# A change to a kernel

A Trainium2 kernel in raw Bass. Each change is traced through the code before it is run; then its result is given, and at the end why.

## The inputs

From the reference program:

~~~python
kernel_name = 'mk_gnn_resnorm_d1_gnn_r32_07c37c'
_drawn_inputs = setup_inputs
def setup_inputs(seed: int=0):
    np.random.seed(seed)
    _w = jnp.asarray
    def _rec_inputs():
        import jax
        import jax.numpy as jnp
        _gk = jax.random.key(seed)
        x = -0.000202 + 1 * jax.random.normal(jax.random.fold_in(_gk, 1), (50000, 128), jnp.float32)
        src = jax.random.randint(jax.random.fold_in(_gk, 2), (25000,), 0, 50000, jnp.int32)
        dst = jnp.minimum((50000 * jax.random.uniform(jax.random.fold_in(_gk, 3), (25000,)) ** 2.0).astype(jnp.int32), 49999)
        _o = jnp.argsort(dst, stable=True)
        src = src[_o]
        dst = dst[_o]
        return (x, src, dst)
    x, src, dst = _rec_inputs()
    def _L0_gnn_setup():
        import jax, jax.numpy as jnp
        import numpy as np
        N, E, D, H = (50000, 25000, 128, 4)
        DH = D // H
        BN_EPS = 1e-05
        key = jax.random.key(seed)
        ks = jax.random.split(key, 16)
        s = 0.02
        inp = {'x': jax.random.normal(ks[0], (N, D), dtype=jnp.float32), 'edge_index': jax.random.randint(ks[1], (2, E), 0, N, dtype=jnp.int64), 'Wk': jax.random.normal(ks[2], (D, D), dtype=jnp.float32) * s, 'bk': jnp.zeros((D,), jnp.float32), 'Wm': jax.random.normal(ks[3], (D, D), dtype=jnp.float32) * s, 'bm': jnp.zeros((D,), jnp.float32), 'Wq': jax.random.normal(ks[4], (D, D), dtype=jnp.float32) * s, 'bq': jnp.zeros((D,), jnp.float32), 'W1': jax.random.normal(ks[5], (D, D), dtype=jnp.float32) * s, 'b1': jnp.zeros((D,), jnp.float32), 'gamma': jnp.ones((D,), jnp.float32), 'beta': jnp.zeros((D,), jnp.float32), 'W2': jax.random.normal(ks[6], (D, D), dtype=jnp.float32) * s, 'b2': jnp.zeros((D,), jnp.float32)}
        return inp
    _L0_gnn_all = _L0_gnn_setup()
    _L0_gnn_in = {k: v for k, v in _L0_gnn_all.items() if k in ('Wk', 'bk', 'Wm', 'bm', 'Wq', 'bq', 'W1', 'b1', 'gamma', 'beta', 'W2', 'b2')}
    del _L0_gnn_all
    return {'x': x, 'src': src, 'dst': dst, 'L0_gnn_Wk': _L0_gnn_in['Wk'], 'L0_gnn_bk': _L0_gnn_in['bk'], 'L0_gnn_Wm': _L0_gnn_in['Wm'], 'L0_gnn_bm': _L0_gnn_in['bm'], 'L0_gnn_Wq': _L0_gnn_in['Wq'], 'L0_gnn_bq': _L0_gnn_in['bq'], 'L0_gnn_W1': _L0_gnn_in['W1'], 'L0_gnn_b1': _L0_gnn_in['b1'], 'L0_gnn_gamma': _L0_gnn_in['gamma'], 'L0_gnn_beta': _L0_gnn_in['beta'], 'L0_gnn_W2': _L0_gnn_in['W2'], 'L0_gnn_b2': _L0_gnn_in['b2']}
def setup_inputs(seed=0):
    import zlib
    import numpy as np
    out = dict(_drawn_inputs(seed))
    spreads = {'L0_gnn_bk': (0.0, 0.8),
     'L0_gnn_bm': (0.0, 0.1),
     'L0_gnn_bq': (0.0, 0.8),
     'L0_gnn_b1': (0.0, 0.8),
     'L0_gnn_gamma': (1.0, 0.547),
     'L0_gnn_beta': (0.0, 0.503),
     'L0_gnn_b2': (0.0, 0.1)}
    factors = {'L0_gnn_Wk': 8.0, 'L0_gnn_Wq': 8.0}
    for name, (base, spread) in spreads.items():
        noise = np.random.default_rng([zlib.crc32(name.encode()), seed]).standard_normal(out[name].shape)
        drawn = base * np.exp(spread * noise) if base else spread * noise
        out[name] = jnp.asarray(drawn.astype(out[name].dtype))
    for name, factor in factors.items():
        out[name] = (out[name] * factor).astype(out[name].dtype)
    return out
~~~

## The kernel

This version passes the check below. Parts that the changes do not touch are left out, as marked.

~~~python
import math
from contextlib import ExitStack
import concourse.bass as bass
from concourse import mybir
F32 = mybir.dt.float32
BF16 = mybir.dt.bfloat16
I32 = mybir.dt.int32
U16 = mybir.dt.uint16
ALU = mybir.AluOpType
ACT = mybir.ActivationFunctionType
AX = mybir.AxisListType
N = 50000
E = 25000
D = 128
H = 4
DH = D // H
EPS = 1e-5
P = 128
TILES = -(-E // P)
U = 7
GROUPS = TILES // U
PAIRS = GROUPS // 2
GW = U * P
ROWS = TILES * P
SORT = 256
SR = TILES // 2
LP = E // SORT
NPP = 390
CN = 13
CHUNKS = NPP // CN
RINGD = 6
CW = CN * D
TAIL = N - P * NPP
LOW = -1.0e30
SKIP = 100000
HALF = N // 2
def build(nc, x, src, dst, Wk, bk, Wm, bm, Wq, bq, W1, b1, gamma, beta, W2, b2, y, DEBUG=None):
    ctx = ExitStack()
    with ctx:
        def sb(name, shape, dt=F32):
            return ctx.enter_context(nc.sbuf_tensor(name, shape, dt))
        def sem(name):
            return ctx.enter_context(nc.semaphore(name))
        xdst_d = nc.dram_tensor("xdst_d", [GROUPS, P, GW], F32).ap()
        scores_d = nc.dram_tensor("scores_d", [ROWS, H], F32).ap()
        alpha_d = nc.dram_tensor("alpha_d", [ROWS, H], F32).ap()
        same_d = nc.dram_tensor("same_d", [P * SORT], BF16).ap()
# ... lines 48 to 51 left out
        wk, wq, wm, w1, w2 = (sb(n, [P, D]) for n in ("wk", "wq", "wm", "w1", "w2"))
# ... lines 53 to 60 left out
        big = sb("big", [P, ROWS])
# ... lines 62 to 66 left out
        rows = sb("rows", [P, 2, GW])
        ringA = sb("ringA", [P, 2, GW])
        ringB = sb("ringB", [P, 2, GW])
        flags = sb("flags", [P, 2, GW + 2], BF16)
        small = sb("small", [P, 2, U * H])
        sc = sb("sc", [P, TILES * H])
        gs = sb("gs", [P, H, TILES])
# ... lines 74 to 76 left out
        lnst = sb("lnst", [P, RINGD, CN * 6])
        lnsm = sb("lnsm", [P, RINGD, 8, CN])
        room = sb("room", [P, RINGD * CW])
        used = [0]
        def take(n):
            used[0] += n
            assert used[0] <= RINGD * CW
            return room[:, used[0] - n:used[0]]
# ... lines 85 to 99 left out
        xin = [room[:, i * CW:(i + 1) * CW] for i in range(RINGD)]
        PS = [ctx.enter_context(nc.psum_tensor(f"ps{i}", [P, 1024], F32)) for i in range(4)]
        pace = {n: sem(f"pace_{n}") for n in ("sp", "pool", "act", "dve", "pe")}
# ... lines 103 to 107 left out
        dve_step, act_step, pe_step, pool_step = sem("dve_step"), sem("act_step"), sem("pe_step"), sem("pool_step")
# ... lines 109 to 136 left out
        weights_ready = sem("weights_ready")
        a_out = [sem(f"a_out{h}") for h in range(2)]
        alpha_in = sem("alpha_in")
        f_in = [sem(f"f_in{h}") for h in range(2)]
        o_made = sem("o_made")
        o_turned = sem("o_turned")
        run_sums = sem("run_sums")
        h_made = sem("h_made")
        h_kept = sem("h_kept")
# ... lines 146 to 152 left out
        d_in = [sem(f"d_in{i}") for i in range(RINGD)]
        d_out = [sem(f"d_out{i}") for i in range(RINGD)]
        d_added, d_var, d_sd, d_scale, d_done = (sem(f"d_{n}") for n in ("added", "var", "sd", "scale", "done"))
        tail_in, tail_out = sem("tail_in"), sem("tail_out")
        e_in = [sem(f"e_in{h}") for h in range(2)]
        e_relu, e_made, e_read, e_var, e_sd, e_scale, e_done = (
            sem(f"e_{n}") for n in ("relu", "made", "read", "var", "sd", "scale", "done"))
        e_out = [sem(f"e_out{h}") for h in range(2)]
        def hold(eng, name, s, value):
            if isinstance(value, int):
                if value > 0:
                    eng.wait_ge(s, value)
            else:
                eng.wait_ge(s, value)
                eng.sem_inc(pace[name], 1)
        class Steps:
            def __init__(self, eng, name, s):
                self.eng, self.name, self.sem, self.n, self.local = eng, name, s, 0, 0
            def __call__(self, ins):
                ins.then_inc(self.sem, 1)
                self.local += 1
            def skip(self, n):
                self.eng.sem_inc(self.sem, n)
                self.local += n
            def settle(self):
                hold(self.eng, self.name, self.sem, self.n + self.local)
            def loop(self, eng, first, last, body):
                self.n, self.local = self.n + self.local, 0
                start = self.n
                body(first)
                self.settle()
                once = self.local
                self.local = 0
                with eng.Fori(first + 1, last) as i:
                    self.n = start + once + (i - (first + 1)) * once
                    body(i)
                    self.settle()
                    assert self.local == once, (self.local, once)
                self.n, self.local = start + (last - first) * once, 0
        def group(t, g):
            return t[:, bass.ds(g * GW, GW)]
        block = ctx.enter_context(nc.Block())
        @block.sync
        def _(sp):
# ... lines 197 to 210 left out
            def save(i):
                for h in range(2):
                    hold(sp, "sp", kd_in[h], (i + 1) * 16 * U)
                    sp.dma_start(xdst_d[bass.ds(2 * i + h, 1), :, :].rearrange("o p n -> (o p) n"),
                                 rows[:, h, :]).then_inc(kd_saved[h], 16)
            save(0)
            with sp.Fori(1, PAIRS) as i:
                save(i)
            sp.wait_ge(s_kept, GROUPS)
            sp.dma_start(scores_d.rearrange("(p t) h -> p (t h)", p=P), sc[:, :]).then_inc(scores_out, 16)
            for h in range(2):
                sp.wait_ge(a_out[h], 16 * U * PAIRS)
            sp.dma_start(sc[:, :], alpha_d.rearrange("(p t) h -> p (t h)", p=P)).then_inc(alpha_in, 16)
            sp.wait_ge(marks_out, 16)
            def load_marks(i):
                for h in range(2):
                    g = 2 * i + h
                    hold(sp, "sp", h_kept, g - 1)
                    sp.dma_start(flags[:, h, 0:GW + 1],
                                 same_d[bass.ds(g * GW, GW + 1)].partition_broadcast(P)).then_inc(f_in[h], 16)
            load_marks(0)
            with sp.Fori(1, PAIRS) as i:
                load_marks(i)
            xv = x[0:P * NPP, :].rearrange("(p n) d -> p (n d)", p=P)
            sp.wait_ge(weights_ready, 2)
            def dense(i):
                for k in range(RINGD):
                    hold(sp, "sp", d_out[k], i * 16)
                    sp.dma_start(xin[k], xv[:, bass.ds((RINGD * i + k) * CW, CW)]).then_inc(d_in[k], 16)
            dense(0)
            with sp.Fori(1, CHUNKS // RINGD) as i:
                dense(i)
            sp.wait_ge(d_out[0], 16 * (CHUNKS // RINGD))
            sp.dma_start(xin[0][0:TAIL, 0:D], x[P * NPP:N, :]).then_inc(tail_in, 16)
            def load_rows(i):
                for h in range(2):
                    g = 2 * i + h
                    hold(sp, "sp", e_done, g - 1)
                    sp.dma_start(ringB[:, h, :],
                                 xdst_d[bass.ds(g, 1), :, :].rearrange("o p n -> (o p) n")).then_inc(e_in[h], 16)
            for h in range(2):
                sp.wait_ge(kd_saved[h], 16 * PAIRS)
            load_rows(0)
            with sp.Fori(1, PAIRS) as i:
                load_rows(i)
            for k in range(RINGD):
                sp.wait_ge(d_out[k], 16 * (CHUNKS // RINGD))
            sp.wait_ge(tail_out, 16)
            for h in range(2):
                sp.wait_ge(e_out[h], 16 * U * PAIRS)
        @block.gpsimd
        def _(pool):
# ... lines 263 to 294 left out
            def ahead(index, i, h, extra=None):
                g = 2 * i + h
                step(pool.tensor_copy(stage[:, h, :], index[:, bass.ds(g * U, U)]))
                if extra is not None:
                    step(pool.tensor_copy(small[:, h, :], extra[:, bass.ds(g * U * H, U * H)]))
                step.settle()
            def gather(i, h, table, index, out, width, done):
                ahead(index, i, h)
                for k in range(U):
                    pool.indirect_dma_start(
                        out=out[:, h, k * width:(k + 1) * width], out_offset=None, in_=table,
                        in_offset=bass.IndirectOffsetOnAxis(ap=stage[:, h, k:k + 1], axis=0)).then_inc(done[h], 16)
            pool.wait_ge(indexed, 1)
            def keys(i):
                for h in range(2):
                    hold(pool, "pool", kd_turned, 2 * i + h - 1)
                    hold(pool, "pool", kd_saved[h], i * 16)
                    gather(i, h, x[:, :], dst_i, rows, D, kd_in)
            step.loop(pool, 0, PAIRS, keys)
            pool.wait_ge(kd_turned, GROUPS)
            for h in range(2):
                pool.wait_ge(kd_saved[h], 16 * PAIRS)
            def scores(i):
                for h in range(2):
                    hold(pool, "pool", qs_turned, 2 * i + h - 1)
                    gather(i, h, x[:, :], src_i, rows, D, qs_in)
# ... lines 321 to 324 left out
            def by_src(i):
                for h in range(2):
                    hold(pool, "pool", g_kept, 2 * i + h - 1)
                    gather(i, h, scores_d[:, :], row_i, small, H, g_in)
# ... lines 329 to 331 left out
            def to_dst(i):
                for h in range(2):
                    hold(pool, "pool", a_out[h], i * 16 * U)
                    ahead(row_i, i, h, gsf)
                    for k in range(U):
                        pool.indirect_dma_start(
                            out=alpha_d[:, :], out_offset=bass.IndirectOffsetOnAxis(ap=stage[:, h, k:k + 1], axis=0),
                            in_=small[:, h, k * H:(k + 1) * H], in_offset=None).then_inc(a_out[h], 16)
# ... lines 340 to 343 left out
            def weigh(i):
                for h in range(2):
                    g = 2 * i + h
                    hold(pool, "pool", o_turned, g - 1)
                    pool.tensor_tensor(ringA[:, h, :].rearrange("p (n d) -> p n d", d=DH),
                                       group(big, g).rearrange("p (n d) -> p n d", d=DH),
                                       sc[:, bass.ds(g * U * H, U * H)].unsqueeze(2).to_broadcast([P, U * H, DH]),
                                       ALU.mult).then_inc(o_made, 1)
# ... lines 352 to 355 left out
            def add(i):
                for k in range(RINGD):
                    hold(pool, "pool", d_in[k], (i + 1) * 16)
                    v = xin[k].rearrange("p (n d) -> p n d", d=D)
                    pool.tensor_tensor(v, v, rest[:, :].unsqueeze(1).to_broadcast([P, CN, D]),
                                       ALU.add).then_inc(d_added, 1)
# ... lines 362 to 364 left out
            pool.wait_ge(tail_in, 16)
            pool.tensor_tensor(xin[0][0:TAIL, 0:D], xin[0][0:TAIL, 0:D], rest[0:TAIL, :], ALU.add).then_inc(d_added, 1)
            for k in range(RINGD):
                pool.wait_ge(d_out[k], 16 * (CHUNKS // RINGD))
            pool.wait_ge(tail_out, 16)
            def finals(i):
                for h in range(2):
                    hold(pool, "pool", e_out[h], i * 16 * U)
                    ahead(out_i, i, h)
                    hold(pool, "pool", e_done, 2 * i + h + 1)
                    for k in range(U):
                        pool.indirect_dma_start(
                            out=y[:, :], out_offset=bass.IndirectOffsetOnAxis(ap=stage[:, h, k:k + 1], axis=0),
                            in_=rows[:, h, k * D:(k + 1) * D], in_offset=None,
                            bounds_check=N - 1, oob_is_err=False).then_inc(e_out[h], 16)
            step.loop(pool, 0, PAIRS, finals)
        @block.scalar
        def _(act):
            step = Steps(act, "act", act_step)
            act.wait_ge(biases_in, 16 * 7)
            def keys(i):
                for h in range(2):
                    g = 2 * i + h
                    hold(act, "act", kd_turned, g + 1)
                    hold(act, "act", k_made, g - 1)
                    act.activation(ringA[:, h, :], PS[0][:, 0:GW], ACT.Identity).then_inc(kx_ready, 1)
                    hold(act, "act", k_made, g + 1)
                    act.activation(group(big, g), PS[1][:, 0:GW], ACT.Identity, bias=bkc[:, 0:1]).then_inc(k_kept, 1)
            keys(0)
            with act.Fori(1, PAIRS) as i:
                keys(i)
            act.wait_ge(k_made, GROUPS)
            def scores(i):
                for h in range(2):
                    g = 2 * i + h
                    hold(act, "act", qs_turned, g + 1)
                    hold(act, "act", m_made, g - 1)
                    act.activation(ringA[:, h, :], PS[0][:, 0:GW], ACT.Identity).then_inc(qx_ready, 1)
            scores(0)
            with act.Fori(1, PAIRS) as i:
# ... lines 405 to 407 left out
            def square(i):
                for h in range(2):
                    g = 2 * i + h
                    hold(act, "act", h_kept, g + 1)
                    step.settle()
                    step(act.activation(rows[:, h, :], group(big, g), ACT.Square,
                                        accum_out=sums[:, 1, bass.ds(g, 1)]))
                    act.sem_inc(pace["act"], 1)
# ... lines 416 to 421 left out
            act.activation(bn[:, 8:9], bn[:, 7:8], ACT.Relu).then_inc(bn_rest, 1)
            def normalise(n, k, p, data, out, done):
                for j in range(n):
                    ins = act.activation(out[0:p, j * D:(j + 1) * D], data[0:p, j * D:(j + 1) * D], ACT.Identity,
                                         bias=lnsm[0:p, k, 6, j:j + 1], scale=lnsm[0:p, k, 5, j:j + 1])
                ins.then_inc(done, 1)
            def root(n, k, p, sd):
                act.activation(lnsm[0:p, k, 4, 0:n], lnsm[0:p, k, 3, 0:n], ACT.Sqrt, scale=1.0 / D,
                               bias=epsc[0:p, 0:1]).then_inc(sd, 1)
            yv = y[0:P * NPP, :].rearrange("(p n) d -> p (n d)", p=P)
            def store(c, k):
                hold(act, "act", d_scale, c + 1)
                normalise(CN, k, P, xin[k], xin[k], d_done)
                hold(act, "act", d_done, c + 1)
                act.dma_start(yv[:, bass.ds(c * CW, CW)], xin[k]).then_inc(d_out[k], 16)
            def dense(i):
                for k in range(RINGD):
                    c = RINGD * i + k
                    hold(act, "act", d_var, c + 1)
                    root(CN, k, P, d_sd)
                    if not isinstance(c, int) or c > 0:
                        store(c - 1, (k - 1) % RINGD)
            dense(0)
            with act.Fori(1, CHUNKS // RINGD) as i:
                dense(i)
            store(CHUNKS - 1, RINGD - 1)
            act.wait_ge(d_var, CHUNKS + 1)
            root(1, 0, TAIL, d_sd)
            act.wait_ge(d_scale, CHUNKS + 1)
            normalise(1, 0, TAIL, xin[0], xin[0], d_done)
            act.wait_ge(d_done, CHUNKS + 1)
            act.dma_start(y[P * NPP:N, :], xin[0][0:TAIL, 0:D]).then_inc(tail_out, 16)
            def relu(g, h):
                hold(act, "act", e_made, g - 1)
                act.activation(ringA[:, h, :], group(big, g), ACT.Relu, bias=bn[:, 7:8],
                               scale=bn[:, 5:6]).then_inc(e_relu, 1)
            def edge_root(g, h):
                hold(act, "act", e_var, g + 1)
                root(U, h, P, e_sd)
            def final(g, h, scattered):
                hold(act, "act", e_scale, g + 1)
                hold(act, "act", e_out[h], scattered * 16 * U)
                normalise(U, h, P, ringB[:, h, :], rows[:, h, :], e_done)
            relu(0, 0)
            relu(1, 1)
            edge_root(0, 0)
            with act.Fori(1, PAIRS) as i:
                for h in range(2):
                    g = 2 * i + h
                    relu(g, h)
                    edge_root(g - 1, 1 - h)
                    final(g - 2, h, i - 1)
            edge_root(GROUPS - 1, 1)
            final(GROUPS - 2, 0, PAIRS - 1)
            final(GROUPS - 1, 1, PAIRS - 1)
        @block.vector
        def _(dve):
            step = Steps(dve, "dve", dve_step)
            def two(view, w):
                return view.rearrange("p (n two s) -> p n two s", two=2, s=w)
            def exchange(a, b, w):
                ia, ib = two(a, w), two(b, w)
                step.settle()
                step(dve.tensor_tensor(ib[:, :, 0, :], ia[:, :, 0, :], ia[:, :, 1, :], ALU.min))
                step(dve.tensor_tensor(ib[:, :, 1, :], ia[:, :, 0, :], ia[:, :, 1, :], ALU.max))
                return b, a
            def mirror(a, b, w):
                ia, ib = two(a, w), two(b, w)
                step.settle()
                step(dve.tensor_tensor(ib[:, :, 0, :], ia[:, :, 0, :], ia[:, :, 1, ::-1], ALU.min))
                step(dve.tensor_tensor(ib[:, :, 1, :], ia[:, :, 0, ::-1], ia[:, :, 1, :], ALU.max))
                return b, a
            def sign(a, b, col):
                step.settle()
                step(dve.tensor_scalar(b, a, signs[:, col:col + 1], None, ALU.mult))
                return b, a
# ... lines 498 to 538 left out
            def high(values, tmp1, tmp2, out):
                step.settle()
                step(dve.tensor_scalar(tmp1, values, float(HALF), None, ALU.is_ge))
                step(dve.tensor_scalar(tmp2, values, 2.0, -float(2 * HALF + 32767), ALU.mult, ALU.add))
                step.settle()
                step(dve.tensor_tensor(tmp1, tmp1, tmp2, ALU.mult))
                step.settle()
                step(dve.tensor_scalar(tmp2, values, -1.0, float(HALF + 32895), ALU.mult, ALU.add))
                step.settle()
                step(dve.tensor_tensor(out, tmp1, tmp2, ALU.add))
# ... lines 549 to 561 left out
            def mark(same, n):
                dve.sem_inc(sorted_keys, 1)
                step(dve.tensor_tensor(same[:, 1:SORT], key1[:, 1:SORT], key1[:, 0:SORT - 1], ALU.is_equal))
                dve.wait_ge(shifted, 2 * n + 1)
                step(dve.tensor_tensor(same[:, 0:1], key1[:, 0:1], PS[0][:, 0:1], ALU.is_equal))
                step.settle()
                dve.sem_inc(marks, 1)
                dve.wait_ge(shifted, 2 * n + 2)
                rows_ = P if n == 0 else SR
                step(dve.tensor_copy(same[0:rows_, SORT:SORT + 1], PS[0][0:rows_, 2:3]))
                step.settle()
# ... lines 573 to 657 left out
            def take_scores(i):
                for h in range(2):
                    g = 2 * i + h
                    hold(dve, "dve", g_in[h], (i + 1) * 16 * U)
                    dve.tensor_copy(gs[:, :, bass.ds(g * U, U)],
                                    small[:, h, :].rearrange("p (t h) -> p h t", h=H)).then_inc(g_kept, 1)
# ... lines 664 to 667 left out
            K = H + 1
# ... lines 669 to 704 left out
            def forward(count, data, mask, start, op0, op1, whole):
                step.settle()
                for j in range(count):
                    step(dve.tensor_tensor_scan(fwds[j], mask, data[j], start, op0, op1))
                cross(count, False, lambda j: fwds[j][:, SORT - 1:SORT], whole, start, op0, op1)
                for j in range(count):
                    step(dve.tensor_tensor_scan(fwds[j], mask, data[j], carry[0:SR, j:j + 1], op0, op1))
                step.settle()
            def backward(count, whole):
                for j in range(count):
                    step(dve.scalar_tensor_tensor(fwds[j], sn_, 0.0, fwds[j], ALU.is_equal, ALU.mult))
                step.settle()
                for j in range(count):
                    step(dve.tensor_tensor_scan(bwds[j][:, ::-1], sn_[:, ::-1], fwds[j][:, ::-1], 0.0,
                                                ALU.mult, ALU.add))
                cross(count, True, lambda j: bwds[j][:, 0:1], whole, 0.0, ALU.mult, ALU.add)
                for j in range(count):
                    step(dve.tensor_tensor_scan(bwds[j][:, ::-1], sn_[:, ::-1], fwds[j][:, ::-1],
                                                carry[0:SR, j:j + 1], ALU.mult, ALU.add))
                step.settle()
# ... lines 725 to 752 left out
            def scan(g, h, i):
                hold(dve, "dve", o_turned, g + 1)
                hold(dve, "dve", f_in[h], i * 16)
                hold(dve, "dve", h_made, g - 1)
                hold(dve, "dve", run_sums, g)
                first = isinstance(g, int) and g == 0
                dve.tensor_tensor_scan(ringB[:, h, :], flags[:, h, 0:GW], PS[0][:, 0:GW],
                                       0.0 if first else ringB[:, 1 - h, GW - 1:GW],
                                       ALU.mult, ALU.add).then_inc(run_sums, 1)
            def keep(g, h):
                hold(dve, "dve", h_made, g + 1)
                dve.scalar_tensor_tensor(group(big, g), flags[:, h, 1:GW + 1], 0.0, PS[1][:, 0:GW],
                                         ALU.is_equal, ALU.mult,
                                         accum_out=sums[:, 0, bass.ds(g, 1)]).then_inc(h_kept, 1)
            scan(0, 0, 1)
            with dve.Fori(1, PAIRS) as i:
                for h in range(2):
                    g = 2 * i + h
                    keep(g - 2, h)
                    scan(g - 1, 1 - h, i + h)
            scan(GROUPS - 1, 1, PAIRS)
            keep(GROUPS - 2, 0)
            keep(GROUPS - 1, 1)
            dve.wait_ge(squares, 1)
            dve.wait_ge(h_kept, GROUPS)
            step(dve.tensor_reduce(bn[:, 0:2], sums[:, :, :], AX.X, ALU.add))
            step.settle()
# ... lines 780 to 798 left out
            step.settle()
            dve.sem_inc(rest_ready, 1)
            def moments(n, k, p, data, var):
                s = lnst[0:p, k, 0:6 * n].rearrange("p (n s) -> p n s", s=6)
                q = lnsm[0:p, k]
                for j in range(n):
                    step(dve.bn_stats(lnst[0:p, k, 6 * j:6 * j + 6], data[0:p, j * D:(j + 1) * D]))
                step.settle()
                step(dve.tensor_tensor(q[:, 0, 0:n], s[:, :, 1], s[:, :, 4], ALU.add))
                step(dve.tensor_tensor(q[:, 1, 0:n], s[:, :, 1], s[:, :, 4], ALU.subtract))
                step(dve.tensor_tensor(q[:, 2, 0:n], s[:, :, 2], s[:, :, 5], ALU.add))
                step.settle()
                step(dve.tensor_tensor(q[:, 1, 0:n], q[:, 1, 0:n], q[:, 1, 0:n], ALU.mult))
                step.settle()
                dve.scalar_tensor_tensor(q[:, 3, 0:n], q[:, 1, 0:n], D / 4.0, q[:, 2, 0:n],
                                         ALU.mult, ALU.add).then_inc(var, 1)
            def factors(n, k, p, ready):
                q = lnsm[0:p, k]
                step(dve.reciprocal(q[:, 5, 0:n], q[:, 4, 0:n]))
                step.settle()
                dve.scalar_tensor_tensor(q[:, 6, 0:n], q[:, 0, 0:n], -0.5, q[:, 5, 0:n],
                                         ALU.mult, ALU.mult).then_inc(ready, 1)
            def dense(i):
                for k in range(RINGD):
                    c = RINGD * i + k
                    hold(dve, "dve", d_added, c + 1)
                    hold(dve, "dve", d_done, c - RINGD + 1)
                    moments(CN, k, P, xin[k], d_var)
                    if isinstance(c, int) and c == 0:
                        step.skip(1)
                    else:
                        hold(dve, "dve", d_sd, c)
                        factors(CN, (k - 1) % RINGD, P, d_scale)
            step.loop(dve, 0, CHUNKS // RINGD, dense)
            dve.wait_ge(d_sd, CHUNKS)
            factors(CN, RINGD - 1, P, d_scale)
            dve.wait_ge(d_added, CHUNKS + 1)
            dve.wait_ge(d_done, CHUNKS)
            moments(1, 0, TAIL, xin[0], d_var)
            dve.wait_ge(d_sd, CHUNKS + 1)
            factors(1, 0, TAIL, d_scale)
            dve.wait_ge(d_done, CHUNKS + 1)
            def edges(i):
                for h in range(2):
                    g = 2 * i + h
                    if isinstance(g, int) and g == 0:
                        step.skip(1)
                    else:
                        hold(dve, "dve", e_sd, g)
                        factors(U, 1 - h, P, e_scale)
                    hold(dve, "dve", e_in[h], (i + 1) * 16)
                    z = ringB[:, h, :]
                    zv = z.rearrange("p (n d) -> p n d", d=D)
                    step(dve.tensor_tensor(zv, zv, b2r[:, :].unsqueeze(1).to_broadcast([P, U, D]), ALU.add))
                    step.settle()
                    hold(dve, "dve", e_made, g + 1)
                    dve.tensor_tensor(z, z, PS[h][:, 0:GW], ALU.add).then_inc(e_read, 1)
                    hold(dve, "dve", e_read, g + 1)
                    hold(dve, "dve", e_done, g - 1)
                    moments(U, h, P, z, e_var)
            step.loop(dve, 0, PAIRS, edges)
            dve.wait_ge(e_sd, GROUPS)
            factors(U, 1, P, e_scale)
        @block.tensor
        def _(pe):
            pe.wait_ge(consts, 1)
            def wide(out, w, data):
                pe.matmul(out[:, 0:512], w[:, :], data[:, 0:512], start=True, stop=True)
                return pe.matmul(out[:, 512:GW], w[:, :], data[:, 512:GW], start=True, stop=True)
            def flip(out, data):
                for k in range(U):
                    last = pe.transpose(out[:, k * P:(k + 1) * P], data[:, k * P:(k + 1) * P], ident[:, :])
                return last
            def after_sort(n):
                pe.wait_ge(sorted_keys, n + 1)
                if n:
                    pe.wait_ge(kx_ready, GROUPS)
                    pe.wait_ge(k_kept, GROUPS)
                pe.matmul(PS[0][:, 0:1], down[:, :], key1[:, SORT - 1:SORT], start=True, stop=True).then_inc(shifted, 1)
                pe.wait_ge(marks, 2 * n + 1)
# ... lines 879 to 892 left out
            def keys(i):
                for h in range(2):
                    g = 2 * i + h
                    hold(pe, "pe", kd_in[h], (i + 1) * 16 * U)
                    hold(pe, "pe", kx_ready, g)
                    flip(PS[0], rows[:, h, :]).then_inc(kd_turned, 1)
                    hold(pe, "pe", kx_ready, g + 1)
                    hold(pe, "pe", k_kept, g)
                    wide(PS[1], wk, ringA[:, h, :]).then_inc(k_made, 1)
            keys(0)
            with pe.Fori(1, PAIRS) as i:
# ... lines 904 to 906 left out
            def scores(i):
                for h in range(2):
                    g = 2 * i + h
                    hold(pe, "pe", qs_in[h], (i + 1) * 16 * U)
                    hold(pe, "pe", qx_ready, g)
                    flip(PS[0], rows[:, h, :]).then_inc(qs_turned, 1)
                    hold(pe, "pe", qx_ready, g + 1)
                    hold(pe, "pe", qk_ready, g)
                    wide(PS[1], wq, ringA[:, h, :]).then_inc(q_made, 1)
                    hold(pe, "pe", m_kept, g)
                    for k in range(U):
# ... lines 918 to 927 left out
            with pe.Fori(1, PAIRS) as i:
                scores(i)
            pe.wait_ge(g_kept, GROUPS)
            for h in range(H):
                for c in range(2):
# ... lines 933 to 953 left out
            pe.wait_ge(weights_ready, 1)
            def flip_sums(g, h):
                hold(pe, "pe", o_made, g + 1)
                hold(pe, "pe", run_sums, g)
                flip(PS[0], ringA[:, h, :]).then_inc(o_turned, 1)
            def first_layer(g, h):
                hold(pe, "pe", run_sums, g + 1)
                hold(pe, "pe", h_kept, g)
                wide(PS[1], w1, ringB[:, h, :]).then_inc(h_made, 1)
            flip_sums(0, 0)
            flip_sums(1, 1)
            first_layer(0, 0)
# ... lines 966 to 972 left out
            pe.matmul(PS[2][:, 0:D], bn[:, 8:9].to_broadcast([P, P]), w2[:, :], start=True, stop=True)\
              .then_inc(rest_made, 1)
            def edges(i):
                for h in range(2):
                    g = 2 * i + h
                    hold(pe, "pe", e_relu, g + 1)
                    hold(pe, "pe", e_read, g - 1)
                    for k in range(U):
                        last = pe.matmul(PS[h][:, k * D:(k + 1) * D], ringA[:, h, k * P:(k + 1) * P], w2[:, :],
                                         start=True, stop=True)
                    last.then_inc(e_made, 1)
# ... lines 984 to 986 left out
_NAMES = ["x", "src", "dst", "L0_gnn_Wk", "L0_gnn_bk", "L0_gnn_Wm", "L0_gnn_bm", "L0_gnn_Wq", "L0_gnn_bq",
          "L0_gnn_W1", "L0_gnn_b1", "L0_gnn_gamma", "L0_gnn_beta", "L0_gnn_W2", "L0_gnn_b2"]
def kernel(**inputs):
# ... lines 990 to 994 left out
    for name in _NAMES:
        a = np.ascontiguousarray(inputs[name])
        arrays[f"in_{name}"] = a
        args.append(nc.dram_tensor(f"in_{name}", a.shape, mybir.dt.from_np(a.dtype), kind="ExternalInput").ap())
    y = nc.dram_tensor("y", (N, D), F32, kind="ExternalOutput").ap()
# ... lines 1000 to 1002 left out
~~~

## The check

Each version is built for the chip and then run in the instruction-level simulator with its race detector on. The run must end, and the outputs must be finite and agree with the reference within bounds. A version can fail by a data race, a semaphore race, a deadlock, NaN or inf, wrong values, a read of memory that it has not written, or a refusal by the build. The simulator fills memory that was never written with NaN and refuses most reads of bytes that still belong to an earlier tile.

## Change 1, to the kernel above

~~~diff
--- before.py
+++ after.py
@@ -20,6 +20,7 @@
 U = 7
 GROUPS = TILES // U
 PAIRS = GROUPS // 2
+QUADS = GROUPS // 4
 GW = U * P
 ROWS = TILES * P
 SORT = 256
@@ -30,6 +31,7 @@
 CHUNKS = NPP // CN
 RINGD = 6
 CW = CN * D
+CA = 9
 TAIL = N - P * NPP
 LOW = -1.0e30
 SKIP = 100000
@@ -67,7 +69,7 @@
         rows = sb("rows", [P, 2, GW])
         ringA = sb("ringA", [P, 2, GW])
         ringB = sb("ringB", [P, 2, GW])
-        flags = sb("flags", [P, 2, GW + 2], BF16)
+        flags = sb("flags", [P, 4, GW + 2], BF16)
         small = sb("small", [P, 2, U * H])
         sc = sb("sc", [P, TILES * H])
         gs = sb("gs", [P, H, TILES])
@@ -137,7 +139,7 @@
         weights_ready = sem("weights_ready")
         a_out = [sem(f"a_out{h}") for h in range(2)]
         alpha_in = sem("alpha_in")
-        f_in = [sem(f"f_in{h}") for h in range(2)]
+        f_in = [sem(f"f_in{h}") for h in range(4)]
         o_made = sem("o_made")
         o_turned = sem("o_turned")
         run_sums = sem("run_sums")
@@ -153,8 +155,9 @@
         d_in = [sem(f"d_in{i}") for i in range(RINGD)]
         d_out = [sem(f"d_out{i}") for i in range(RINGD)]
         d_added, d_var, d_sd, d_scale, d_done = (sem(f"d_{n}") for n in ("added", "var", "sd", "scale", "done"))
+        d_part = sem("d_part")
         tail_in, tail_out = sem("tail_in"), sem("tail_out")
-        e_in = [sem(f"e_in{h}") for h in range(2)]
+        e_in = [sem(f"e_in{h}") for h in range(4)]
         e_relu, e_made, e_read, e_var, e_sd, e_scale, e_done = (
             sem(f"e_{n}") for n in ("relu", "made", "read", "var", "sd", "scale", "done"))
         e_out = [sem(f"e_out{h}") for h in range(2)]
@@ -174,6 +177,8 @@
             def skip(self, n):
                 self.eng.sem_inc(self.sem, n)
                 self.local += n
+            def until(self, local):
+                hold(self.eng, self.name, self.sem, self.n + local)
             def settle(self):
                 hold(self.eng, self.name, self.sem, self.n + self.local)
             def loop(self, eng, first, last, body):
@@ -223,13 +228,13 @@
             sp.dma_start(sc[:, :], alpha_d.rearrange("(p t) h -> p (t h)", p=P)).then_inc(alpha_in, 16)
             sp.wait_ge(marks_out, 16)
             def load_marks(i):
-                for h in range(2):
-                    g = 2 * i + h
-                    hold(sp, "sp", h_kept, g - 1)
+                for h in range(4):
+                    g = 4 * i + h
+                    hold(sp, "sp", h_kept, g - 3)
                     sp.dma_start(flags[:, h, 0:GW + 1],
                                  same_d[bass.ds(g * GW, GW + 1)].partition_broadcast(P)).then_inc(f_in[h], 16)
             load_marks(0)
-            with sp.Fori(1, PAIRS) as i:
+            with sp.Fori(1, QUADS) as i:
                 load_marks(i)
             xv = x[0:P * NPP, :].rearrange("(p n) d -> p (n d)", p=P)
             sp.wait_ge(weights_ready, 2)
@@ -243,15 +248,18 @@
             sp.wait_ge(d_out[0], 16 * (CHUNKS // RINGD))
             sp.dma_start(xin[0][0:TAIL, 0:D], x[P * NPP:N, :]).then_inc(tail_in, 16)
             def load_rows(i):
-                for h in range(2):
-                    g = 2 * i + h
-                    hold(sp, "sp", e_done, g - 1)
-                    sp.dma_start(ringB[:, h, :],
+                for h in range(4):
+                    g = 4 * i + h
+                    hold(sp, "sp", e_done, g - 3)
+                    sp.dma_start(xin[h][:, 0:GW],
                                  xdst_d[bass.ds(g, 1), :, :].rearrange("o p n -> (o p) n")).then_inc(e_in[h], 16)
             for h in range(2):
                 sp.wait_ge(kd_saved[h], 16 * PAIRS)
+            for k in range(RINGD):
+                sp.wait_ge(d_out[k], 16 * (CHUNKS // RINGD))
+            sp.wait_ge(tail_out, 16)
             load_rows(0)
-            with sp.Fori(1, PAIRS) as i:
+            with sp.Fori(1, QUADS) as i:
                 load_rows(i)
             for k in range(RINGD):
                 sp.wait_ge(d_out[k], 16 * (CHUNKS // RINGD))
@@ -430,21 +438,19 @@
                                bias=epsc[0:p, 0:1]).then_inc(sd, 1)
             yv = y[0:P * NPP, :].rearrange("(p n) d -> p (n d)", p=P)
             def store(c, k):
+                hold(act, "act", d_var, c + 1)
+                root(CN, k, P, d_sd)
                 hold(act, "act", d_scale, c + 1)
-                normalise(CN, k, P, xin[k], xin[k], d_done)
+                normalise(CA, k, P, xin[k], xin[k], d_done)
                 hold(act, "act", d_done, c + 1)
+                hold(act, "act", d_part, c + 1)
                 act.dma_start(yv[:, bass.ds(c * CW, CW)], xin[k]).then_inc(d_out[k], 16)
             def dense(i):
                 for k in range(RINGD):
-                    c = RINGD * i + k
-                    hold(act, "act", d_var, c + 1)
-                    root(CN, k, P, d_sd)
-                    if not isinstance(c, int) or c > 0:
-                        store(c - 1, (k - 1) % RINGD)
+                    store(RINGD * i + k, k)
             dense(0)
             with act.Fori(1, CHUNKS // RINGD) as i:
                 dense(i)
-            store(CHUNKS - 1, RINGD - 1)
             act.wait_ge(d_var, CHUNKS + 1)
             root(1, 0, TAIL, d_sd)
             act.wait_ge(d_scale, CHUNKS + 1)
@@ -460,20 +466,22 @@
                 root(U, h, P, e_sd)
             def final(g, h, scattered):
                 hold(act, "act", e_scale, g + 1)
-                hold(act, "act", e_out[h], scattered * 16 * U)
-                normalise(U, h, P, ringB[:, h, :], rows[:, h, :], e_done)
-            relu(0, 0)
-            relu(1, 1)
-            edge_root(0, 0)
-            with act.Fori(1, PAIRS) as i:
-                for h in range(2):
-                    g = 2 * i + h
-                    relu(g, h)
-                    edge_root(g - 1, 1 - h)
-                    final(g - 2, h, i - 1)
-            edge_root(GROUPS - 1, 1)
-            final(GROUPS - 2, 0, PAIRS - 1)
-            final(GROUPS - 1, 1, PAIRS - 1)
+                hold(act, "act", e_out[h % 2], scattered * 16 * U)
+                normalise(U, h, P, xin[h], rows[:, h % 2, :], e_done)
+            def edges(i):
+                for h in range(4):
+                    g = 4 * i + h
+                    relu(g, h % 2)
+                    if not isinstance(g, int) or g > 0:
+                        edge_root(g - 1, (h - 1) % 4)
+                    if not isinstance(g, int) or g > 1:
+                        final(g - 2, (h - 2) % 4, 2 * i + h // 2 - 1)
+            edges(0)
+            with act.Fori(1, QUADS) as i:
+                edges(i)
+            edge_root(GROUPS - 1, 3)
+            final(GROUPS - 2, 2, PAIRS - 1)
+            final(GROUPS - 1, 3, PAIRS - 1)
         @block.vector
         def _(dve):
             step = Steps(dve, "dve", dve_step)
@@ -756,23 +764,28 @@
                 hold(dve, "dve", h_made, g - 1)
                 hold(dve, "dve", run_sums, g)
                 first = isinstance(g, int) and g == 0
-                dve.tensor_tensor_scan(ringB[:, h, :], flags[:, h, 0:GW], PS[0][:, 0:GW],
-                                       0.0 if first else ringB[:, 1 - h, GW - 1:GW],
+                r = h % 2
+                dve.tensor_tensor_scan(ringB[:, r, :], flags[:, h, 0:GW], PS[2 * r][:, 0:GW],
+                                       0.0 if first else ringB[:, 1 - r, GW - 1:GW],
                                        ALU.mult, ALU.add).then_inc(run_sums, 1)
             def keep(g, h):
                 hold(dve, "dve", h_made, g + 1)
-                dve.scalar_tensor_tensor(group(big, g), flags[:, h, 1:GW + 1], 0.0, PS[1][:, 0:GW],
+                dve.scalar_tensor_tensor(group(big, g), flags[:, h, 1:GW + 1], 0.0, PS[2 * (h % 2) + 1][:, 0:GW],
                                          ALU.is_equal, ALU.mult,
                                          accum_out=sums[:, 0, bass.ds(g, 1)]).then_inc(h_kept, 1)
-            scan(0, 0, 1)
-            with dve.Fori(1, PAIRS) as i:
-                for h in range(2):
-                    g = 2 * i + h
-                    keep(g - 2, h)
-                    scan(g - 1, 1 - h, i + h)
-            scan(GROUPS - 1, 1, PAIRS)
-            keep(GROUPS - 2, 0)
-            keep(GROUPS - 1, 1)
+            def run_group(i):
+                for h in range(4):
+                    g = 4 * i + h
+                    if not isinstance(g, int) or g > 1:
+                        keep(g - 2, (h - 2) % 4)
+                    if not isinstance(g, int) or g > 0:
+                        scan(g - 1, (h - 1) % 4, i + (h > 0))
+            run_group(0)
+            with dve.Fori(1, QUADS) as i:
+                run_group(i)
+            keep(GROUPS - 2, 2)
+            scan(GROUPS - 1, 3, QUADS)
+            keep(GROUPS - 1, 3)
             dve.wait_ge(squares, 1)
             dve.wait_ge(h_kept, GROUPS)
             step(dve.tensor_reduce(bn[:, 0:2], sums[:, :, :], AX.X, ALU.add))
@@ -799,11 +812,13 @@
             step.settle()
             dve.sem_inc(rest_ready, 1)
             def moments(n, k, p, data, var):
+                for j in range(n):
+                    step(dve.bn_stats(lnst[0:p, k, 6 * j:6 * j + 6], data[0:p, j * D:(j + 1) * D]))
+                step.settle()
+                small_moments(n, k, p, var)
+            def small_moments(n, k, p, var):
                 s = lnst[0:p, k, 0:6 * n].rearrange("p (n s) -> p n s", s=6)
                 q = lnsm[0:p, k]
-                for j in range(n):
-                    step(dve.bn_stats(lnst[0:p, k, 6 * j:6 * j + 6], data[0:p, j * D:(j + 1) * D]))
-                step.settle()
                 step(dve.tensor_tensor(q[:, 0, 0:n], s[:, :, 1], s[:, :, 4], ALU.add))
                 step(dve.tensor_tensor(q[:, 1, 0:n], s[:, :, 1], s[:, :, 4], ALU.subtract))
                 step(dve.tensor_tensor(q[:, 2, 0:n], s[:, :, 2], s[:, :, 5], ALU.add))
@@ -818,20 +833,66 @@
                 step.settle()
                 dve.scalar_tensor_tensor(q[:, 6, 0:n], q[:, 0, 0:n], -0.5, q[:, 5, 0:n],
                                          ALU.mult, ALU.mult).then_inc(ready, 1)
+            def finish(c, k, base):
+                hold(dve, "dve", d_sd, c + 1)
+                step(dve.reciprocal(lnsm[:, k, 5, :], lnsm[:, k, 4, :]))
+                step.until(base + 1)
+                dve.scalar_tensor_tensor(lnsm[:, k, 6, :], lnsm[:, k, 0, :], -0.5, lnsm[:, k, 5, :],
+                                         ALU.mult, ALU.mult).then_inc(d_scale, 1)
+                hold(dve, "dve", d_scale, c + 1)
+                for j in range(CA, CN):
+                    row = xin[k][:, j * D:(j + 1) * D]
+                    ins = dve.tensor_scalar(row, row, lnsm[:, k, 5, j:j + 1], lnsm[:, k, 6, j:j + 1],
+                                            ALU.mult, ALU.add)
+                    if j < CN - 1:
+                        step(ins)
+                ins.then_inc(d_part, 1)
+            OWN = CN + 4 + 1 + CN - CA - 1
+            def chunk(c, k):
+                first = isinstance(c, int) and c == 0
+                kp = (k - 1) % RINGD
+                base = step.local
+                s = lnst[:, kp, :].rearrange("p (n s) -> p n s", s=6)
+                q = lnsm[:, kp]
+                def stats(a, b):
+                    for j in range(a, b):
+                        step(dve.bn_stats(lnst[:, k, 6 * j:6 * j + 6], xin[k][:, j * D:(j + 1) * D]))
+                hold(dve, "dve", d_added, c + 1)
+                stats(0, 4)
+                if first:
+                    step.skip(3)
+                else:
+                    hold(dve, "dve", d_done, c - RINGD)
+                    step.until(base - OWN + CN + 4)
+                    step(dve.tensor_tensor(q[:, 0, :], s[:, :, 1], s[:, :, 4], ALU.add))
+                    step(dve.tensor_tensor(q[:, 1, :], s[:, :, 1], s[:, :, 4], ALU.subtract))
+                    step(dve.tensor_tensor(q[:, 2, :], s[:, :, 2], s[:, :, 5], ALU.add))
+                stats(4, 7)
+                if first:
+                    step.skip(1)
+                else:
+                    step.until(base + 7)
+                    step(dve.tensor_tensor(q[:, 1, :], q[:, 1, :], q[:, 1, :], ALU.mult))
+                stats(7, 10)
+                if not first:
+                    step.until(base + 11)
+                    dve.scalar_tensor_tensor(q[:, 3, :], q[:, 1, :], D / 4.0, q[:, 2, :],
+                                             ALU.mult, ALU.add).then_inc(d_var, 1)
+                stats(10, CN)
+                assert step.local == base + CN + 4
+                if first:
+                    step.skip(CN - CA)
+                else:
+                    finish(c - 1, kp, step.local)
+                assert step.local == base + OWN
             def dense(i):
                 for k in range(RINGD):
-                    c = RINGD * i + k
-                    hold(dve, "dve", d_added, c + 1)
-                    hold(dve, "dve", d_done, c - RINGD + 1)
-                    moments(CN, k, P, xin[k], d_var)
-                    if isinstance(c, int) and c == 0:
-                        step.skip(1)
-                    else:
-                        hold(dve, "dve", d_sd, c)
-                        factors(CN, (k - 1) % RINGD, P, d_scale)
+                    chunk(RINGD * i + k, k)
             step.loop(dve, 0, CHUNKS // RINGD, dense)
-            dve.wait_ge(d_sd, CHUNKS)
-            factors(CN, RINGD - 1, P, d_scale)
+            k = RINGD - 1
+            step.settle()
+            small_moments(CN, k, P, d_var)
+            finish(CHUNKS - 1, k, step.local)
             dve.wait_ge(d_added, CHUNKS + 1)
             dve.wait_ge(d_done, CHUNKS)
             moments(1, 0, TAIL, xin[0], d_var)
@@ -839,26 +900,25 @@
             factors(1, 0, TAIL, d_scale)
             dve.wait_ge(d_done, CHUNKS + 1)
             def edges(i):
-                for h in range(2):
-                    g = 2 * i + h
+                for h in range(4):
+                    g = 4 * i + h
                     if isinstance(g, int) and g == 0:
                         step.skip(1)
                     else:
                         hold(dve, "dve", e_sd, g)
-                        factors(U, 1 - h, P, e_scale)
+                        factors(U, (h - 1) % 4, P, e_scale)
                     hold(dve, "dve", e_in[h], (i + 1) * 16)
-                    z = ringB[:, h, :]
+                    z = xin[h][:, 0:GW]
                     zv = z.rearrange("p (n d) -> p n d", d=D)
                     step(dve.tensor_tensor(zv, zv, b2r[:, :].unsqueeze(1).to_broadcast([P, U, D]), ALU.add))
                     step.settle()
                     hold(dve, "dve", e_made, g + 1)
-                    dve.tensor_tensor(z, z, PS[h][:, 0:GW], ALU.add).then_inc(e_read, 1)
+                    dve.tensor_tensor(z, z, PS[h % 2][:, 0:GW], ALU.add).then_inc(e_read, 1)
                     hold(dve, "dve", e_read, g + 1)
-                    hold(dve, "dve", e_done, g - 1)
                     moments(U, h, P, z, e_var)
-            step.loop(dve, 0, PAIRS, edges)
+            step.loop(dve, 0, QUADS, edges)
             dve.wait_ge(e_sd, GROUPS)
-            factors(U, 1, P, e_scale)
+            factors(U, 3, P, e_scale)
         @block.tensor
         def _(pe):
             pe.wait_ge(consts, 1)
@@ -954,12 +1014,12 @@
             pe.wait_ge(weights_ready, 1)
             def flip_sums(g, h):
                 hold(pe, "pe", o_made, g + 1)
-                hold(pe, "pe", run_sums, g)
-                flip(PS[0], ringA[:, h, :]).then_inc(o_turned, 1)
+                hold(pe, "pe", run_sums, g - 1)
+                flip(PS[2 * h], ringA[:, h, :]).then_inc(o_turned, 1)
             def first_layer(g, h):
                 hold(pe, "pe", run_sums, g + 1)
-                hold(pe, "pe", h_kept, g)
-                wide(PS[1], w1, ringB[:, h, :]).then_inc(h_made, 1)
+                hold(pe, "pe", h_kept, g - 1)
+                wide(PS[2 * h + 1], w1, ringB[:, h, :]).then_inc(h_made, 1)
             flip_sums(0, 0)
             flip_sums(1, 1)
             first_layer(0, 0)
~~~

### Trace

1. Hunks in order.
- Constants: QUADS = 28//4 = 7, CA = 9. Known values: TILES 196, GROUPS 28, PAIRS 14, GW 896, CHUNKS 30, RINGD 6, CW 1664, TAIL 80.
- `flags` goes to 4 slots; `f_in`, `e_in` go to 4 semaphores; `d_part` is new.
- `Steps.until` is new: a wait on a count below what has been issued.
- SP: `load_marks` by fours; `load_rows` writes `xin[h][:, 0:GW]` after waiting for `d_out` and `tail_out`.
- Scalar: `store` takes in the root, normalises 9 of 13 rows and waits `d_part`; edge `final` reads `xin[h]`.
- Vector: `scan`/`keep` use PS[0..3]; `moments` is split; `chunk`/`finish` replace dense; `edges` runs by fours and loses its `e_done` wait.
- Tensor: `flip_sums` uses PS[2h], `first_layer` uses PS[2h+1].

2. Space. `flags` grows by 2*898*2 = 3592 bytes a partition. The total cannot be formed, since declarations are left out; growth is small. Five semaphores are added; their total is not printed.

3. Marks ring. Is a slot overwritten early? Slot h for g was last read by keep(g-4). `hold(sp, "sp", h_kept, g - 3)` demands 28-style counts: for g=4, h_kept >= 1, which is keep(0). For g=27, 24, which is keep(23). Scan of g-1 waits `i + (h > 0)` loads: i=1, h=0 gives scan(3, 3) with 16; h=1 gives scan(4, 0) with 32. The last, scan(27, 3, 7), waits 112. All match.

4. PSUM in the scan phase. Each PS tensor is 4 KiB, so two banks; four of them fill the eight. flip_sums(2, 0) rewrites PS[0] after run_sums >= 1, meaning scan(0) has read it. first_layer(2, 0) rewrites PS[1] after h_kept >= 1, meaning keep(0). ringB[r] is rewritten by scan(g) after h_made >= g-1, which is first_layer(g-2). The carry comes through `run_sums >= g`. The loop of the tensor engine is left out after first_layer(0, 0). On the vector queue the order is scan(0), keep(0), scan(1), keep(1), scan(2); keep(0) needs first_layer(0), which needs only scan(0). No cycle appears in the printed part. Earlier users of PS[2] and PS[3] are partly left out and are not guessed at.

5. Edge phase. `xin[h]` for g is loaded after e_done >= g-3, which is final(g-4), the last reader. The first load waits for all `d_out` and `tail_out`, so the dense chunks and the tail have left. Does losing `e_done, g - 1` free `lnsm` too soon? factors(g) writes lnsm[h, 5] and [h, 6], last read by final(g-4). The vector engine has passed `hold(dve, "dve", e_in[h], (i + 1) * 16)`, whose DMA was issued after e_done >= g-3. That chain replaces the wait. `rows[:, h % 2]` is rewritten after `2 * i + h // 2 - 1` scatters: i=1, h=2 is group 4, slot 0, 2 earlier scatters, value 2. Right. The end, groups 26 and 27, uses 13. Right.

6. Dense progress. store(c) waits d_var c+1 and d_scale c+1; both come from chunk(c+1), which needs d_added c+2 and d_done c-5. Pool needs the load of c+1, which needs d_out of c-5. All earlier than c, but for the d_sd c+1 that `finish(c)` waits for, which store(c)'s own root gives before its d_scale wait. For c=29 the code after the loop gives d_var and `finish`. No deadlock.

7. Dense buffers. Vector rows 9..12 and Scalar rows 0..8 of xin[k] are disjoint, and the store waits both d_done and d_part. The two pointer scalars are fp32 [P, 1], as the Trainium skill's VectorE page asks (same dtype). lnsm[kp] 5 is rewritten by `finish(c-1)`: its older readers, store(c-7) and the vector's own scalar_tensor_tensor and tensor_scalars, precede d_out, hence the load, hence the d_added already waited. The tail rewrites column 0 of slot 0 only after d_done >= 30.

8. Step counts. OWN = 13+4+1+13-9-1 = 21. Chunk issues 4, 3, 3, 1, 3, 3 steps = 17, then a reciprocal and three tensor_scalars = 21. `until(base + 7)` covers the three tensor_tensors, `until(base + 11)` the square, and `finish` waits for all steps issued. In a steady chunk `until(base - OWN + CN + 4)` is base-4, all 13 statistics of the chunk before, which that chunk's own... the statistics of c-1 were already forced by the full-count wait in finish(c-2). Safe.

9. Chunk 0 differs: no `finish` runs in it. Its issues are stats(0,4), `skip(3)`, stats(4,7), `skip(1)`, stats(7,10), stats(10,13), `skip(4)`: 13 real increments and 8 by `self.eng.sem_inc(self.sem, n)`. Chunk 1 has base 21, issues four statistics, passes d_done (1-6 is not positive) and then `until(21 - 21 + 17)`, value 17. Which increments can make 17? In program order they are the 13 statistics and the first 4 skipped counts.

10. But is `sem_inc` ordered behind the statistics' completion? The Trainium skill's PSUM page says a sequencer-only semaphore operation fires once earlier instructions are dispatched, not finished. Then all 8 skipped counts can land early, and 17 is met with 9 statistics done. The tensor_tensors next read `s[:, :, 1]` and `s[:, :, 4]` of lnst slot 0, all 13 groups, columns 9..12 perhaps unwritten. Nothing else stands between: d_added >= 2 comes from Pool and says nothing of the vector pipeline. The VectorE page says its drain does not make a same-engine read after write safe. Earlier `skip` uses were followed by `settle`, a full count; this is the first partial one.

11. Does timing hide it? Pool's add of chunk 1 probably outlasts the 13 statistics, so values would likely be right; the ordering is still not given by the wait. `until(28)` later in chunk 1 is sound: by then 8 skips and 20 real steps are needed, which are 13 + 7.

12. Weighing: the scan, edge and dense rings close by printed waits. One open place remains, chunk 1's wait for 17 on `dve_step`, which skipped counts or statistics can meet alternately. If the simulator keeps `sem_inc` in order behind vector completions, the version passes; if it follows the sequencer rule, the detector reports a semaphore race at that wait, before the lnst read can be named a data race. The forecast is a semaphore race, with a pass close behind.

Verdict before the run: it fails with a semaphore race (chance of passing: 47 in 100).

### Result

The version failed with a data race.

~~~text
RaceCondition: Single-core race (core 0)
READ(lnst) without proper synchronization with prior op WRITE(lnst) which is DVE instruction #621, but this READ is only synchronized with DVE instructions through #620.
Prior Instruction I-3200 : DVE BNStats out=[dt.float32@lnst_set+54:[[468, 128], [1, 6]]] in=[dt.float32@room_set+1152:[[9984, 128], [1, 128]]]  update:S[dve_step]++1
Current Instruction I-3211 : DVE TensorTensor wait:S[dve_step]>=748 out=[dt.float32@lnsm_set:[[624, 128], [1, 13]]] in=[dt.float32@lnst_set+1:[[468, 128], [6, 13]], dt.float32@lnst_set+4:[[468, 128], [6, 13]]] op=AluOpType.add  update:S[dve_step]++1
~~~

## Trying a fix

Step 10 found it: the read of `lnst` is chunk 1's first `tensor_tensor`; 748 is its 17. Eight skipped counts plus nine statistics, through #620, make 17; #621 at +54 is `j` = 9. Chunk 0 needs a full count before its last skip.

~~~diff
--- before.py
+++ after.py
@@ -882,4 +882,5 @@
                 assert step.local == base + CN + 4
                 if first:
+                    step.settle()
                     step.skip(CN - CA)
                 else:
~~~

At the new `settle` exactly 17 counts have been issued in chunk 0, 13 statistics and 4 skipped, so the wait needs every statistic. The last four skipped counts and all later ones follow it, and chunk 1's wait for 17 is then harmless. `step.local` does not change, so both asserts hold, and the wait depends on no other engine. Later chunks already have the full wait in `finish`. The remaining risk is a hidden fault in the edge phase or in left-out lines. Chance of passing: 84 in 100.

The patched version passed the check.

The pass confirms that a full count before chunk 0's `step.skip(CN - CA)` closes the race; the patched version was not run on a chip. The patch cures the fault. "Chunk 0 needs a full count before its last skip" is too strong: a full count in chunk 1 before the read would also serve. Given up is an overlap, once: chunk 1's `stats(0, 4)` now follows completion of chunk 0's statistics.

## Why change 1 failed

The rule that decides the case is that a partial count proves only what must complete whichever way the count is met. The Trainium skill's PSUM page gives the half about `sem_inc`: a sequencer operation may fire while earlier engine instructions are still in flight. Before the change, `moments` ran `step.settle()` after its `bn_stats` and before reading `lnst`, so the skipped count could not stand in for a statistic.

On a chip harm looks unlikely: the VectorE page measured that one intervening DVE operation removes the stale read, and at least four statistics lie between. It did not measure `bn_stats`; not run.

The trace in hindsight. Steps 8 to 10 hold. Step 12 went wrong: "the detector reports a semaphore race at that wait, before the lnst read can be named a data race". That precedence was assumed. The increments and the wait are all issued by one engine's queue, and the fault is that the count proves too little: a write and a later read of `lnst` are left unordered, which is a data race.

Step 11 looked to Pool's add to hide the timing. The nearer fact is that chunk 0's last statistic is followed by chunk 1's `stats(0, 4)` on the same queue. Step 10 quoted the VectorE warning without its exception for an intervening operation.

The patched version keeps the partial waits of the later chunks and passes, which agrees with step 8's finding that the full count in `finish` protects them.

To carry over. For a partial-count wait on a semaphore that also takes bare `sem_inc` counts, subtract every such count issued so far before deciding which engine instructions that wait alone proves complete. Then add what earlier waits have already proved, as the patch's `settle` does. If the increments all come from one engine's own compute instructions and `sem_inc`s, none from a DMA, the wait is on that engine too, and a write and a read of the same bytes are still unordered, the fault is a data race on that buffer.
